# A change to a kernel

A Trainium2 kernel in raw Bass. Each change is traced through the code before it is run; then its result is given, and at the end why.

## The inputs

From the reference program:

~~~python
kernel_name = 'mk_conv_preact_d4_conv_nchw2048_r2_3e54d6'
~~~

The reference program's inputs, by name, type and shape:

~~~text
x: float32 [4, 1024, 32, 32]
L0_conv_cfc_w: float32 [1024, 3]
L0_conv_bn_w: float32 [1024]
L0_conv_bn_b: float32 [1024]
L1_conv_cfc_w: float32 [1024, 3]
L1_conv_bn_w: float32 [1024]
L1_conv_bn_b: float32 [1024]
L2_conv_cfc_w: float32 [1024, 3]
L2_conv_bn_w: float32 [1024]
L2_conv_bn_b: float32 [1024]
L3_conv_conv_w: float32 [1024, 1024, 1, 9]
L3_conv_conv_b: float32 [1024]
L3_conv_prelu_a: float32 []
~~~

## The kernel

This version passes the check below. Parts that the changes do not touch are left out, as marked.

~~~python
import concourse.bass as bass
from concourse import mybir
from contextlib import ExitStack
import itertools
def gated_norm_and_column_scan_kernel(nc, x_cols, w_t, gate_params, conv_bias, prelu_slope, out_cols):
    fp32 = mybir.dt.float32
    fp32r = mybir.dt.float32r
    bf16 = mybir.dt.bfloat16
    fp16 = mybir.dt.float16
    i32 = mybir.dt.int32
    ALU = mybir.AluOpType
    ACT = mybir.ActivationFunctionType
    AX = mybir.AxisListType
    P, CT, COLS, NH = x_cols.shape
    N = 4
    H = NH // N
    C = CT * P
    PIX = H * COLS
    LAYERS = gate_params.shape[1]
    GROUP = C // 32
    NSTAT = 3
    MEDIAN_RANK = C * NSTAT // 2 - 1
    GN_EPS = 1e-5
# ... lines 24 to 26 left out
    BN_DIV = 1.0 / (1.0 + 1e-5) ** 0.5
    HALF = C // 2
    STEPS = 2 * (COLS - 1)
# ... lines 30 to 35 left out
    TERMS = MARKED + 2
    VALUES = NSTAT * CT
    EACH = VALUES // SHARES // 2 * P
# ... lines 39 to 45 stand in the diff
            return ctx.enter_context(nc.sbuf_tensor(name, shape, dt))
        def pb(name, shape, dt=fp32):
            return ctx.enter_context(nc.psum_tensor(name, shape, dt))
        def sem(name):
            return ctx.enter_context(nc.semaphore(name))
        x_sb = sb("x_sb", [P, CT, COLS, NH])
# ... lines 52 to 61 left out
        a_scale = sb("a_scale", [P, N, CT])
        a_shift = sb("a_shift", [P, N, CT])
        g_scale = sb("g_scale", [P, N, CT])
        g_shift = sb("g_shift", [P, N, CT])
        bias = sb("bias", [P, CT])
        neg_bias = sb("neg_bias", [P, CT])
        slope = sb("slope", [P, 1])
        neg_slope = sb("neg_slope", [P, 1])
        scratch = ExitStack()
        def tmp(name, shape, dt=fp32):
            return scratch.enter_context(nc.sbuf_tensor(name, shape, dt))
        pilot = tmp("pilot", [P, N, CT])
        half_max = tmp("half_max", [P, 2, N, CT])
        last_max = tmp("last_max", [P, N])
# ... lines 76 to 78 left out
        cent = tmp("cent", [P, 1 + NSTAT, N, CT])
        grown = tmp("grown", [P, 2, N, CT])
        unit = tmp("unit", [P, N, NSTAT, CT])
        tall = tmp("tall", [P, N, NSTAT, CT])
        cube = tmp("cube", [P, N, NSTAT + 1, CT])
        below_flags = tmp("below_flags", [P, EACH], mybir.dt.uint8)
        params = tmp("params", [P, LAYERS, NSTAT + 2, CT])
# ... lines 86 to 105 left out
        rstd = tmp("rstd", [P, 2, N, CT])
        var = tmp("var", [P, 2, N, CT])
        t1 = tmp("t1", [P, 2, N, CT])
# ... lines 109 to 114 stand in the diff
        scaled = tmp("scaled", [P, N, CT])
        pulled = tmp("pulled", [P, N, CT])
        scratch.close()
# ... lines 118 to 135 left out
        ps_var = ps_second[:, 0:N * CT]
        ps_mid = ps_second[:, 64:64 + P]
        ps_med = ps_second[:, 256:256 + N]
        ps_lows = ps_second[:, 384:384 + N]
        ps_warm = ps_below[:, 0:512]
# ... lines 141 to 146 stand in the diff
        pairs_added = sem("pairs_added")
        pairs_read = sem("pairs_read")
        means_summed = sem("means_summed")
        pilot_ready = sem("pilot_ready")
# ... lines 151 to 156 stand in the diff
        w_hi_done = sem("w_hi_done")
        w_lo_done = sem("w_lo_done")
        dve_link = sem("dve_link")
# ... lines 160 to 164 left out
        unit_ready = sem("unit_ready")
# ... lines 166 to 212 left out
        def over_rows(v, cts=CT):
            return v[:, :, :].rearrange("p n c -> p c n").unsqueeze(3).broadcast_to([P, cts, N, H])
        def column(w, ct0=0, cts=CT):
            return x_sb[:, ct0:ct0 + cts, bass.ds(w, 1), :].rearrange("p c w m -> p c (w m)")
        def by_image(col):
# ... lines 218 to 223 stand in the diff
        ident_mean = pairs[:, 4 * C:4 * C + P]
        act_passes = 1 + N * CT
        def copies(k):
            pair = x_sb[:, k, COPY_COL:COPY_COL + 2, :].rearrange("p w m -> p (w m)")
            each = unit[:, :, k, :].rearrange("p n c -> p c n").unsqueeze(3).broadcast_to([P, CT, N, MARKS])
            return pair.rearrange("p (c n j) -> p c n j", n=N, j=MARKS), each
        def copied(t):
            return x_sb[:, t // 2, COPY_COL + t % 2, :]
        moves = stage[:, HALF:HALF + ROUNDS * TERMS].rearrange("p (k t) -> p k t", k=ROUNDS)
        moved = cells[:, 0:TERMS]
        last_moved = tall[:, :, :, :].rearrange("p n k c -> p (n k c)")[:, 0:2 * N * (MARKS + 1)]            .rearrange("p (u n j) -> p u n j", u=2, n=N)
        ps_halves = [ps_values[:, r * 512:r * 512 + EACH] for r in range(2)]
        act_signs = stage[:, 0:EACH // 2].bitcast(bf16)
        stage_col = stage[:, :].rearrange("p (c m) -> p c m", c=CT)
        @block.sync
# ... lines 239 to 248 stand in the diff
            sp.dma_start(stage_col, x_cols[:, :, COLS - 1, :]).then_inc(x_again, 16)
            with sp.Fori(0, COLS - 2) as b:
                w = COLS - 1 - b
                sp.compute_val(w)
                sp.wait_ge(out_ready, b + 1)
                sp.dma_start(stage_col, x_cols[:, :, bass.ds(w - 1, 1), :].rearrange("p c w m -> p c (w m)"))\
                    .then_inc(x_again, 16)
                sp.dma_start(out_cols[bass.ds(w, 1)].rearrange("w p (c m) -> p c (w m)", c=CT), column(w))\
                    .then_inc(out_stored, 16)
            sp.wait_ge(out_ready, COLS - 1)
            sp.dma_start(out_cols[1].rearrange("p (c m) -> p c m", c=CT), column(1)).then_inc(out_stored, 16)
            for q in range(4):
                pair = slice(2 * q, 2 * q + 2)
                sp.wait_ge(column_added, (STEPS - 1) * 4 + q + 5)
                sp.dma_start(out_cols[0].rearrange("p (c m) -> p c m", c=CT)[:, pair, :], column(0, 2 * q, 2))\
                    .then_inc(out_stored, 16)
            sp.wait_ge(out_stored, (COLS + 3) * 16)
        @block.gpsimd
        def _(pool):
# ... lines 268 to 327 left out
            for k in range(ROUNDS - 1):
                pool.tensor_scalar(moves[:, k, 0:MARKED].rearrange("p (n j) -> p n j", n=N),
                                   own[:, 0:N].unsqueeze(2).broadcast_to([P, N, MARKS]), STEP[k], 0.0,
# ... lines 331 to 360 stand in the diff
            pool.wait_ge(off_ready, 1)
            pool.tensor_tensor(off, off, cent[:, 1, :, :], ALU.add).then_inc(off_ready, 1)
            pool.wait_ge(off_ready, 2)
            pool.tensor_tensor(off_square, off, off, ALU.mult).then_inc(off_ready, 1)
            pool.wait_ge(consts_ready, CONSTS)
            w_thirds = iter(range(W_THIRDS))
            def split_low():
                for q in itertools.islice(w_thirds, 1):
# ... lines 369 to 374 stand in the diff
                pool.wait_ge(spread_high, layer + 1)
                split_low()
# ... lines 377 to 387 stand in the diff
            def plane_sum(plane, func, out, **affine):
                nonlocal passes
                if passes >= 2:
# ... lines 391 to 394 left out
            def plane_of(n, ct):
                return x_sb[:, ct, :, n * H:(n + 1) * H]
            for ct in range(CT):
                act.wait_ge(pilot_ready, ct + 1)
                act.activation(mean_div[:, :, ct], pilot[:, :, ct], ACT.Copy, scale=-PIX ** -0.5 / H).then_inc(act_shift_done, 1)
# ... lines 400 to 405 stand in the diff
            w_tiles = iter(range(CT))
            def split_high(count):
                for ct in itertools.islice(w_tiles, count):
                    act.wait_ge(w_loaded[ct], 16)
                    act.activation(w_hi[:, ct, :], w_raw[:, ct, :], ACT.Copy).then_inc(w_hi_done, 1)
            def count_signs(layer, k):
                with nc.allow_low_precision(reason="whole numbers up to 384 are exact in float16"):
                    act.activation(act_signs, ps_halves[0], ACT.Sign, bias=moves[:, k, MARKED:MARKED + 1], scale=-1.0,
# ... lines 414 to 417 left out
            for layer in range(LAYERS):
                act.wait_ge(unit_ready, 2 * layer + 1)
# ... lines 420 to 426 left out
                    act.wait_ge(act_counted, layer * ROUNDS + k)
                    count_signs(layer, k)
                act.wait_ge(logits_ready, layer + 1)
# ... lines 430 to 436 stand in the diff
                act.activation(act_buf[:, half], ps_prod[c if bank is None else bank][:, half], ACT.Copy)                    .then_inc(raw_copied, 1)
            def biased_sides(i, c, r):
                act.wait_ge(transposed, i * 4 + (2 * c + r + 1))
                for j in range(2):
                    ct = 4 * c + 2 * r + j
                    last = act.activation(act_buf[:, (2 * r + j) * P:(2 * r + j + 1) * P],
                                          ps_turn[r][:, j * P:(j + 1) * P], ACT.Identity,
                                          bias=bias[:, ct:ct + 1])
                last.then_inc(biased, 1)
                for j in range(2):
                    ct = 4 * c + 2 * r + j
                    last = act.activation(ps_below[:, r * 512 + j * P:r * 512 + (j + 1) * P],
                                          ps_turn[r][:, j * P:(j + 1) * P], ACT.Relu,
                                          bias=neg_bias[:, ct:ct + 1], scale=-1.0)
                last.then_inc(negated, 1)
# ... lines 452 to 469 left out
            for j in range(2):
                part = slice((2 + j) * P, (3 + j) * P)
                act.activation(act_buf[:, part], ps_prod[0][:, part], ACT.Copy).then_inc(raw_copied, 1)
            for j in range(2):
                act.wait_ge(transposed, final * 4 + 4 + j)
                act.activation(ps_below[:, 512 + j * P:512 + (j + 1) * P], ps_last_below[j], ACT.Relu,
                               bias=neg_bias[:, CT - 2 + j:CT - 1 + j], scale=-1.0).then_inc(negated, 1)
        @block.tensor
        def _(pe):
            def keep_warm(count, bank):
                for _ in range(count):
                    pe.matmul(bank[:, :], ones_bf[:, :], ones_bf[:, :].unsqueeze(1).broadcast_to([P, 4, P]), start=True, stop=True)
            pe.wait_ge(scale_ready, 1)
            for b in range(2):
                pe.wait_ge(x_loaded[0][b], 16)
                for w in range(b * COLS // 2, (b + 1) * COLS // 2):
                    last = pe.matmul(ps_sums[0], ident_mean, x_sb[:, 0, w, :], start=(w == 0), stop=(w == COLS - 1))
                last.then_inc(pairs_read, 1)
            added = 0
            for ct in range(1, CT):
                if ct >= 2:
                    pe.wait_ge(means_summed, ct - 1)
                for b in range(2):
                    parts = 2 if ct == CT - 1 and b == 1 else 1
                    for part in range(parts):
                        added += 1
                        pe.wait_ge(pairs_added, added)
                        for w in range(part * COLS // 8, COLS // 4 if part == parts - 1 else COLS // 8):
                            last = pe.matmul(ps_sums[ct % 2], ident_mean, pair_sums[:, ct % 2, b, w, :],
                                             start=(b == 0 and w == 0), stop=(b == 1 and w == COLS // 4 - 1))
                    last.then_inc(pairs_read, 1)
# ... lines 501 to 503 left out
            for layer in range(LAYERS + 1):
                pe.wait_ge(means_asked, layer + 1)
                if layer == 0:
                    pe.matmul(ps_means, group_ones[:, :], cent[:, 1, :, :].rearrange(flat), start=True, stop=True)\
                        .then_inc(means_given, 1)
                    keep_warm(2, ps_warm)
                    pe.wait_ge(vars_asked, 1)
                    pe.matmul(ps_var, group_ones[:, :], cent[:, 0, :, :].rearrange(flat), start=True, stop=True)\
                        .then_inc(vars_given, 1)
                else:
                    pe.matmul(ps_means, group_ones[:, :], gated_mean[:, :, :].rearrange(flat), start=False, stop=True)\
                        .then_inc(means_given, 1)
                    pe.wait_ge(vars_asked, layer + 1)
                    pe.matmul(ps_var, group_ones[:, :], grown[:, 0, :, :].rearrange(flat), start=True, stop=True)\
# ... lines 518 to 526 stand in the diff
                    elif t == 2:
                        pe.wait_ge(act_copied, layer + 1)
                    elif t == 4:
                        pe.wait_ge(pool_copied, layer + 1)
                    last = pe.transpose(ps_halves[t // NSTAT][:, t % NSTAT * P:(t % NSTAT + 1) * P], copied(t), ident[:, :])
                    if t == NSTAT - 1:
                        last.then_inc(spread_low, 1)
                last.then_inc(spread_high, 1)
                def over_lanes(counts, k):
                    return counts[:, k:k + 1].broadcast_to([P, P])
                for k in range(ROUNDS - 1):
                    keep_warm(4, ps_warm)
# ... lines 539 to 544 left out
                both = "p u n j -> p (u n j)"
                pe.matmul(ps_last, ones_bf[:, :], next_rank[:, :, :, :].rearrange(both), start=True, stop=False)
                firsts = ident[:, 0:MARKED].rearrange("p (n j) -> p n j", n=N)[:, :, 0]
                pe.wait_ge(thr_ready, layer * (ROUNDS - 1) + k)
                pe.matmul(ps_lows, moves[:, k, MARKED:MARKED + 1].broadcast_to([P, P]), firsts, start=True, stop=True)\
                    .then_inc(lows_given, 1)
                pe.wait_ge(act_counted, layer * ROUNDS + k + 1)
                pe.matmul(ps_last, over_lanes(balance, k), last_once[:, :, :, :].rearrange(both), start=False, stop=False)
                pe.wait_ge(dve_counted, layer * ROUNDS + k + 1)
                pe.matmul(ps_last, over_lanes(below, k), last_twice[:, :, :, :].rearrange(both), start=False, stop=True)\
                    .then_inc(floors_ready, 1)
                keep_warm(7, ps_warm)
                pe.wait_ge(tops_ready, layer + 1)
                pe.transpose(ps_mid[0:2 * N, 0:P], tops[:, :], ident[:, :]).then_inc(tops_turned, 1)
                keep_warm(1, ps_warm)
                pe.wait_ge(median_ready, layer + 1)
                pe.matmul(ps_med, middle[:, 0:1].broadcast_to([2 * N, P]), fold[:, :], start=True, stop=True)\
                    .then_inc(median_spread, 1)
                pe.matmul(ps_means, group_ones[:, :], cent[:, 1, :, :].rearrange(flat), start=True, stop=False)
                keep_warm(8, ps_warm)
            pe.wait_ge(w_lo_done, W_THIRDS)
            for _ in range(WARM_UPS):
                pe.matmul(ps_warm, w_hi[:, 0, 0:P], w_hi[:, 0, 0:HALF], start=True, stop=True)
            def unit_products(c, k, between=None, part=None, low=None):
                cols = slice(0, HALF) if part is None else slice(part * 256, part * 256 + 256)
                out = ps_prod[0 if part else c][:, cols]
                w_cols = slice(c * HALF + cols.start, c * HALF + cols.stop)
# ... lines 572 to 585 left out
            def turn(r, copies):
                pe.wait_ge(raw_copied, copies)
                for j in range(2):
                    q = 2 * r + j
                    last = pe.transpose(ps_turn[r][:, j * P:(j + 1) * P], act_buf[:, q * P:(q + 1) * P], ident[:, :])
                last.then_inc(transposed, 1)
            def scan_step(i):
# ... lines 593 to 602 left out
                for k in range(4, CT):
                    if k % 2 == 0:
                        pe.wait_ge(state_ready, i * 4 + (k // 2 + 1))
                    last = unit_products(0, k)
                last.then_inc(product_done, 1)
# ... lines 608 to 610 left out
                for k in range(4, CT):
                    last = unit_products(1, k)
                last.then_inc(product_done, 1)
            def first_step():
# ... lines 615 to 627 left out
                for k in range(6, CT):
                    last = unit_products(0, k)
                last.then_inc(product_done, 1)
# ... lines 631 to 633 left out
                for k in range(4, CT):
                    last = unit_products(1, k)
                last.then_inc(product_done, 1)
            def final_step(i):
# ... lines 638 to 647 left out
                for k in range(4, CT):
                    if k % 2 == 0:
                        pe.wait_ge(state_ready, i * 4 + (k // 2 + 1))
                    last = unit_products(0, k)
                last.then_inc(product_done, 1)
# ... lines 653 to 656 left out
                for k in range(6, CT):
                    last = unit_products(1, k, part=0)
                last.then_inc(product_done, 1)
# ... lines 660 to 662 left out
                for k in range(5, CT):
                    last = unit_products(1, k, part=1)
                last.then_inc(product_done, 1)
# ... lines 666 to 674 left out
        def _(dve):
            links = [0]
            def mark(ins):
                links[0] += 1
                ins.then_inc(dve_link, 1)
                return links[0]
            def after(count):
                dve.wait_ge(dve_link, count)
            def link(ins):
                after(mark(ins))
            unit_marks = [0]
            def root_seed(out, a):
                return mark(dve.tensor_scalar(out.bitcast(i32), a.bitcast(i32), -0.5, float(ROOT_SEED), ALU.mult, ALU.add))
            def root_ratio(v, u, a):
                return mark(dve.scalar_tensor_tensor(v, u, ROOT_SCALE, a, ALU.mult, ALU.mult))
            def root_quadratics(u, v):
                first = mark(dve.scalar_tensor_tensor(u, v, ROOT_FIRST[0], v, ALU.add, ALU.mult))
                return first, mark(dve.scalar_tensor_tensor(v, v, ROOT_SECOND[0], v, ALU.add, ALU.mult))
            def halfway(out, u, base):
                return dve.scalar_tensor_tensor(out, u, ROOT_FIRST[1], base, ALU.add, ALU.mult)
            def rooted(out, v, base):
                return dve.scalar_tensor_tensor(out, v, ROOT_SECOND[1], base, ALU.add, ALU.mult)
            group_var, plane_var = var[:, 0, :, :], var[:, 1, :, :]
            group_rstd, plane_rstd = rstd[:, 0, :, :], rstd[:, 1, :, :]
            def plane_tops(ct, cols, out):
                return dve.tensor_reduce(out, x_sb[:, ct, cols, :].rearrange("p w (n h) -> p n w h", n=N), AX.XY, ALU.max)
            def plane_pilot(ct):
                dve.tensor_reduce(pilot[:, :, ct], x_sb[:, ct, PILOT_COL, :].rearrange("p (n h) -> p n h", n=N), AX.X, ALU.add)\
                    .then_inc(pilot_ready, 1)
            def plane_means(ct):
                dve.wait_ge(pairs_read, 2 * ct + 2)
                return dve.tensor_reduce(cent[:, 1, :, ct], ps_sums[ct % 2].rearrange("p (n h) -> p n h", n=N), AX.X, ALU.add)
            for ct in range(CT):
                dve.wait_ge(x_loaded[ct][0], 16)
                plane_pilot(ct)
                plane_tops(ct, slice(0, COLS // 2), half_max[:, 0, :, ct])
# ... lines 711 to 734 stand in the diff
                dve.wait_ge(means_given, 1)
                means = ps_means.rearrange("p (n c) -> p n c", n=N)
                after(topped)
                dve.wait_ge(off_ready, 2)
                centred = mark(dve.tensor_tensor(cent[:, 1:3, :, :], cent[:, 1:3, :, :],
                                                 means.unsqueeze(1).broadcast_to([P, 2, N, CT]), ALU.subtract))
                dve.wait_ge(act_summed, act_passes)
                dve.wait_ge(off_ready, 3)
                raw = mark(dve.tensor_tensor(plane_var, squares_mean[:, :, :], off_square, ALU.subtract))
                after(centred)
                dve.tensor_tensor(t2[:, 0, :, :], cent[:, 1, :, :], cent[:, 1, :, :], ALU.mult)
                after(raw)
# ... lines 747 to 819 stand in the diff
                    dve.tensor_tensor(tall[:, :, 0:2, :].rearrange("p n k c -> p k n c"), cent[:, 1:3, :, :],
                                      group_rstd.unsqueeze(1).broadcast_to([P, 2, N, CT]), ALU.mult)
                else:
                    dve.tensor_tensor(scaled[:, :, :], a_scale[:, :, :], group_rstd, ALU.mult)
                after(squared)
                ratio = root_ratio(two, one, group_var)
                if more:
                    dve.tensor_tensor(tall[:, :, 2, :], cent[:, 3, :, :], group_rstd, ALU.mult)
                else:
                    dve.tensor_tensor(pulled[:, :, :], pull[:, :, :], group_rstd, ALU.mult)
                after(ratio)
                first, second = root_quadratics(one, two)
                after(first)
                if more:
                    begun = mark(halfway(tall[:, :, 0, :], one, tall[:, :, 0, :]))
                    next_begun = mark(halfway(tall[:, :, 1, :], one, tall[:, :, 1, :]))
                    after(max(begun, second))
                    unit_marks[0] = mark(rooted(unit[:, :, 0, :], two, tall[:, :, 0, :]))
                    after(next_begun)
                    rooted(unit[:, :, 1, :], two, tall[:, :, 1, :]).then_inc(unit_ready, 1)
                    begun = mark(halfway(tall[:, :, 2, :], one, tall[:, :, 2, :]))
                    after(unit_marks[0])
                    dve.tensor_copy(*copies(0)).then_inc(dve_copied, 1)
# ... lines 843 to 852 stand in the diff
                    after(max(begun, second))
# ... lines 854 to 859 stand in the diff
                for k in range(ROUNDS):
                    if k > 0:
                        dve.wait_ge(thr_ready, layer * (ROUNDS - 1) + k)
# ... lines 863 to 865 left out
                    if k < ROUNDS - 1:
                        if layer > 0 and k == 0:
                            dve.tensor_tensor(t1[:, 0, :, :], cent[:, 1, :, :], cent[:, 1, :, :], ALU.mult)
                        if layer > 0 and k == 1:
                            dve.scalar_tensor_tensor(t2[:, 0, :, :], cent[:, 3, :, :], (PIX - 1.0) / PIX,
                                                     cent[:, 3, :, :], ALU.mult, ALU.mult)
                        if layer > 0 and k == 2:
                            dve.tensor_tensor(cent[:, 0, :, :], t1[:, 0, :, :], t2[:, 0, :, :], ALU.add)
                        if k == 3:
                            dve.tensor_tensor(rooted_mean[:, :, :], cent[:, 1, :, :], group_rstd, ALU.mult)
# ... lines 876 to 880 left out
                link(dve.tensor_scalar(last_moves[:, :, :, MARKS], ps_lows.unsqueeze(1).broadcast_to([P, 2, N]),
                                       -STEP[-1], None, ALU.add))
                dve.wait_ge(floors_ready, layer + 1)
                link(dve.scalar_tensor_tensor(last_moved, ps_last.rearrange("p (u n j) -> p u n j", u=2, n=N),
                                              COUNT_LIMIT, last_moves[:, :, :, :], ALU.is_le, ALU.mult))
                link(dve.tensor_reduce(floors[:, :, :], last_moved, AX.X, ALU.add))
                each = values.unsqueeze(1).broadcast_to([P, 2, N, VALUES])
                link(dve.tensor_tensor(spread[:, :, :, :], each,
                                       floors[:, :, :].unsqueeze(3).broadcast_to([P, 2, N, VALUES]), ALU.is_lt))
                link(dve.scalar_tensor_tensor(spread[:, :, :, :], spread[:, :, :, :], -BIG, each,
                                              ALU.mult, ALU.subtract))
# ... lines 892 to 897 stand in the diff
            for layer in range(LAYERS):
# ... lines 899 to 912 stand in the diff
                dve.tensor_reduce(gate[:, :, :], cube[:, :, :, :].rearrange("p n k c -> p n c k"), AX.X, ALU.add)\
                    .then_inc(logits_ready, 1)
                dve.wait_ge(gates_ready, layer + 1)
            next_norm(LAYERS)
            def norm_column(w, count):
                dve.tensor_tensor(by_image(column(w)), by_image(column(w)), over_rows(g_scale), ALU.mult)\
                    .then_inc(norm_scaled, 1)
                dve.wait_ge(norm_scaled, count + 1)
# ... lines 921 to 926 left out
            def state_low(pair, ct0, nth):
                dve.wait_ge(hi_written, nth - 4)
                dve.tensor_tensor(s_lo[:, ct0:ct0 + 2, :], pair,
                                  s_hi[:, ct0:ct0 + 2, :].bitcast(fp32), ALU.subtract).then_inc(state_ready, 1)
            def last_pair(i, w):
                col = column(w, CT - 2, 2)
                above = stage_col[:, CT - 2:CT, :]
                for j in range(2):
                    dve.wait_ge(transposed, i * 4 + 4 + j)
                    dve.tensor_scalar(above[:, j, :], ps_last_above[j], bias[:, CT - 2 + j:CT - 1 + j], 0.0, ALU.add, ALU.max)\
# ... lines 937 to 942 left out
                dve.scalar_tensor_tensor(col, below, neg_slope[:, 0:1], col, ALU.mult, ALU.add).then_inc(column_added, 1)
            def scan_step(i, w, last=False):
                for c in range(2):
# ... lines 946 to 950 left out
                    def add_below(r):
# ... lines 952 to 955 left out
                        dve.scalar_tensor_tensor(col, below, neg_slope[:, 0:1], col, ALU.mult, ALU.add)\
# ... lines 957 to 960 left out
                    if last and c == 1:
# ... lines 962 to 964 left out
                    if not last:
# ... lines 966 to 970 left out
                    if not last:
                        state_high(column(w, 4 * c + 2, 2), 4 * c + 2, nth + 1)
                        state_low(column(w, 4 * c + 2, 2), 4 * c + 2, nth + 1)
            def gated_column(nth):
                dve.wait_ge(x_again, nth * 16)
                dve.tensor_tensor(by_image(stage_col), by_image(stage_col), over_rows(a_scale), ALU.mult)\
                    .then_inc(out_scaled, 1)
                dve.wait_ge(out_scaled, nth)
                dve.tensor_tensor(by_image(stage_col), by_image(stage_col), over_rows(a_shift), ALU.add)\
# ... lines 980 to 984 left out
            def first_state(ct0, cts, shifted, nth, high=None):
                part = slice(ct0, ct0 + cts)
                scale, shift = (v[:, :, part].rearrange("p n c -> p c n").unsqueeze(3)
                                .broadcast_to([P, cts, N, H]) for v in (g_scale, g_shift))
                link(dve.tensor_tensor(by_image(stage_col[:, part, :]), by_image(column(0, ct0, cts)), scale, ALU.mult))
# ... lines 990 to 995 left out
                return dve.tensor_tensor(s_lo[:, part, :], stage_col[:, part, :],
                                         s_hi[:, part, :].bitcast(fp32), ALU.subtract)
# ... lines 998 to 1009 left out
            link(dve.tensor_tensor(both_scale[:, :, :], g_scale[:, :, :], a_scale[:, :, :], ALU.add))
# ... lines 1011 to 1015 left out
            link(dve.tensor_tensor(both_shift[:, :, :], g_shift[:, :, :], a_shift[:, :, :], ALU.add))
# ... lines 1017 to 1019 left out
            with dve.Fori(3, COLS - 2) as i:
# ... lines 1021 to 1023 left out
            dve.wait_ge(norm_ready, COLS - 1)
            scan_step(COLS - 2, COLS - 1)
            gated_column(1)
            output_column(COLS - 1, 1, 4 * COLS)
            with dve.Fori(0, COLS - 2) as b:
                w = COLS - 2 - b
                dve.compute_val(w)
                scan_step(b + (COLS - 1), w)
                gated_column(b + 2)
                output_column(w, b + 2, (b + COLS) * 4 + 4)
            dve.wait_ge(first_gated, 1)
            scan_step(STEPS - 1, 0, last=True)
def kernel(x, L0_conv_cfc_w, L0_conv_bn_w, L0_conv_bn_b, L1_conv_cfc_w, L1_conv_bn_w, L1_conv_bn_b,
# ... lines 1037 to 1042 left out
    p, ct = 128, c // 128
    x_cols = np.ascontiguousarray(x.reshape(n, ct, p, h, w).transpose(2, 1, 4, 0, 3)).reshape(p, ct, w, n * h)
# ... lines 1045 to 1051 left out
    bias = np.ascontiguousarray(by_tile(L3_conv_conv_b)[:, 0, :])
    slope = np.asarray(L3_conv_prelu_a).reshape(1)
    nc = bacc.Bacc("TRN2", target_bir_lowering=False, num_devices=1)
    arrays = {"x_cols": x_cols, "w_t": w_t, "gates": gates, "conv_bias": bias, "prelu_slope": slope}
# ... lines 1056 to 1061 left out
~~~

## The check

Each version is built for the chip and then run in the instruction-level simulator with its race detector on. The run must end, and the outputs must be finite and agree with the reference within bounds. A version can fail by a data race, a semaphore race, a deadlock, NaN or inf, wrong values, a read of memory that it has not written, or a refusal by the build. The simulator fills memory that was never written with NaN and refuses most reads of bytes that still belong to an earlier tile.

## Change 1, to the kernel above

~~~diff
--- before.py
+++ after.py
@@ -39,7 +39,7 @@
     COUNT_LIMIT = 2 * MEDIAN_RANK + 0.5 - SHARES * EACH
     BIG = 1e30
     COPY_COL = COLS - 4
-    WARM_UPS = 12
+    WARM_UPS = 10
     ctx = ExitStack()
     with ctx:
         def sb(name, shape, dt=fp32):
@@ -109,6 +109,7 @@
         t2 = tmp("t2", [P, 2, N, CT])
         gate = tmp("gate", [P, N, CT])
         grow = tmp("grow", [P, N, CT])
+        shifted_by = tmp("shifted_by", [P, N, CT])
         rooted_mean = tmp("rooted_mean", [P, N, CT])
         gated_mean = tmp("gated_mean", [P, N, CT])
         pull = tmp("pull", [P, N, CT])
@@ -141,6 +142,7 @@
         ps_last_below = [ps_group[:, 0:P], ps_second[:, 0:P]]
         ps_last_above = [t[:, 0:P] for t in ps_turn]
         x_loaded = [[sem(f"x_loaded{ct}_{b}") for b in range(2)] for ct in range(CT)]
+        x_last_loaded = sem("x_last_loaded")
         act_summed = sem("act_summed")
         act_shift_done = sem("act_shift_done")
         scale_ready = sem("scale_ready")
@@ -151,6 +153,7 @@
         off_ready = sem("off_ready")
         params_loaded = sem("params_loaded")
         folded = sem("folded")
+        signs_ready = sem("signs_ready")
         masks_started = sem("masks_started")
         masks_ready = sem("masks_ready")
         w_loaded = [sem(f"w_loaded{ct}") for ct in range(CT)]
@@ -218,6 +221,7 @@
             return col.rearrange("p c (n h) -> p c n h", n=N)
         waste = [t[:, :].rearrange("p (w h) -> p w h", w=COLS) for t in (ps_prods, ps_turns)]
         PILOT_COL = COLS // 4
+        LAST_COL = 3 * COLS // 4
         off, off_square = apart[:, 0, :, :], apart[:, 1, :, :]
         ps_sums = [ps_below[:, r * 512:r * 512 + NH] for r in range(2)]
         pair_sums = pairs[:, 0:4 * C].rearrange("p (r b w m) -> p r b w m", r=2, b=2, w=COLS // 4)
@@ -239,10 +243,14 @@
         def _(sp):
             for ct in range(CT):
                 for b in range(2):
-                    cols = slice(b * COLS // 2, (b + 1) * COLS // 2)
+                    cols = slice(b * COLS // 2, LAST_COL if ct == CT - 1 and b == 1 else (b + 1) * COLS // 2)
                     sp.dma_start(x_sb[:, ct, cols, :], x_cols[:, ct, cols, :]).then_inc(x_loaded[ct][b], 16)
+            sp.dma_start(x_sb[:, CT - 1, LAST_COL:COLS, :], x_cols[:, CT - 1, LAST_COL:COLS, :]).then_inc(x_last_loaded, 16)
             for ct in range(CT):
                 sp.dma_start(w_raw[:, ct, :], w_t[:, ct, :]).then_inc(w_loaded[ct], 16)
+            sp.dma_start(params[:, :, :, :], gate_params).then_inc(params_loaded, 16)
+            sp.dma_start(bias[:, :], conv_bias).then_inc(params_loaded, 16)
+            sp.dma_start(slope[:, :], prelu_slope.partition_broadcast(P)).then_inc(params_loaded, 16)
             sp.wait_ge(spread_high, LAYERS)
             sp.dma_start(x_sb[:, :, COPY_COL:COLS, :], x_cols[:, :, COPY_COL:COLS, :]).then_inc(x_back, 16)
             sp.wait_ge(state_ready, 4)
@@ -331,30 +339,20 @@
                                    ALU.mult, ALU.add).then_inc(consts_ready, 1)
                 pool.tensor_scalar(moves[:, k, MARKED + 1:TERMS], places[:, 0:1], STEP[k + 1] - STEP[k], 0.0,
                                    ALU.mult, ALU.add).then_inc(consts_ready, 1)
-            def pair_add(ct, b, w0, count):
-                lower, upper = (slice(COLS // 4 * q + w0, COLS // 4 * q + w0 + count) for q in (2 * b, 2 * b + 1))
-                pool.tensor_tensor(pair_sums[:, ct % 2, b, w0:w0 + count, :], x_sb[:, ct, lower, :], x_sb[:, ct, upper, :],
-                                   ALU.add).then_inc(pairs_added, 1)
+            def pair_add(ct, b, w0, lower, upper, count):
+                pool.tensor_tensor(pair_sums[:, ct % 2, b, w0:w0 + count, :], x_sb[:, ct, lower:lower + count, :],
+                                   x_sb[:, ct, upper:upper + count, :], ALU.add).then_inc(pairs_added, 1)
             for ct in range(1, CT):
                 for b in range(2):
                     pool.wait_ge(x_loaded[ct][b], 16)
                     if ct >= 3:
                         pool.wait_ge(pairs_read, 2 * (ct - 2) + b + 1)
                     if ct == CT - 1 and b == 1:
-                        pair_add(ct, b, 0, COLS // 8)
-                        pair_add(ct, b, COLS // 8, COLS // 8)
+                        pair_add(ct, b, 0, COLS // 2, 5 * COLS // 8, COLS // 8)
+                        pool.wait_ge(x_last_loaded, 16)
+                        pair_add(ct, b, COLS // 8, LAST_COL, 7 * COLS // 8, COLS // 8)
                     else:
-                        pair_add(ct, b, 0, COLS // 4)
-            pool.wait_ge(params_loaded, 48)
-            pool.tensor_scalar(neg_bias[:, :], bias[:, :], -1.0, 0.0, ALU.mult, ALU.add).then_inc(folded, 1)
-            pool.tensor_scalar(neg_slope[:, :], slope[:, :], -1.0, 0.0, ALU.mult, ALU.add).then_inc(folded, 1)
-            for layer in range(LAYERS):
-                pool.tensor_scalar(params[:, layer, NSTAT, :], params[:, layer, NSTAT, :], BN_DIV, 0.0,
-                                   ALU.mult, ALU.add).then_inc(folded, 1)
-                pool.wait_ge(folded, 2 * layer + 3)
-                pool.tensor_tensor(params[:, layer, 0:NSTAT, :], params[:, layer, 0:NSTAT, :],
-                                   params[:, layer, NSTAT, :].unsqueeze(1).broadcast_to([P, NSTAT, CT]),
-                                   ALU.mult).then_inc(folded, 1)
+                        pair_add(ct, b, 0, b * COLS // 2, b * COLS // 2 + COLS // 4, COLS // 4)
             pool.wait_ge(pilot_ready, CT)
             pool.tensor_scalar(off, pilot[:, :, :], -1.0 / H, 0.0, ALU.mult, ALU.add).then_inc(off_ready, 1)
             pool.wait_ge(means_asked, 1)
@@ -369,6 +367,18 @@
                     pool.wait_ge(w_hi_done, q // 3 + 1)
                     pool.tensor_tensor(w_third(w_lo, q), w_third(w_raw, q), w_third(w_hi, q).bitcast(fp32), ALU.subtract)\
                         .then_inc(w_lo_done, 1)
+            def fold_params():
+                pool.wait_ge(params_loaded, 48)
+                for layer in range(LAYERS):
+                    pool.tensor_scalar(params[:, layer, NSTAT, :], params[:, layer, NSTAT, :], BN_DIV, 0.0,
+                                       ALU.mult, ALU.add).then_inc(folded, 1)
+                pool.tensor_scalar(neg_bias[:, :], bias[:, :], -1.0, 0.0, ALU.mult, ALU.add).then_inc(signs_ready, 1)
+                pool.tensor_scalar(neg_slope[:, :], slope[:, :], -1.0, 0.0, ALU.mult, ALU.add).then_inc(signs_ready, 1)
+                pool.wait_ge(folded, LAYERS)
+                for layer in range(LAYERS):
+                    pool.tensor_tensor(params[:, layer, 0:NSTAT, :], params[:, layer, 0:NSTAT, :],
+                                       params[:, layer, NSTAT, :].unsqueeze(1).broadcast_to([P, NSTAT, CT]),
+                                       ALU.mult).then_inc(folded, 1)
             for layer in range(LAYERS):
                 pool.wait_ge(unit_ready, 2 * layer + 2)
                 pool.tensor_copy(*copies(2)).then_inc(pool_copied, 1)
@@ -377,11 +387,10 @@
                 for k in range(1, ROUNDS):
                     pool.wait_ge(thr_ready, layer * (ROUNDS - 1) + k)
                     split_low()
+                if layer == 0:
+                    fold_params()
         @block.scalar
         def _(act):
-            act.dma_start(params[:, :, :, :], gate_params).then_inc(params_loaded, 16)
-            act.dma_start(bias[:, :], conv_bias).then_inc(params_loaded, 16)
-            act.dma_start(slope[:, :], prelu_slope.partition_broadcast(P)).then_inc(params_loaded, 16)
             act.wait_ge(masks_ready, 2)
             act.activation(ps_prods[0:2 * N, 0:1], ones[0:2 * N, 0:1], ACT.Sigmoid).then_inc(act_summed, 1)
             passes = 1
@@ -400,6 +409,8 @@
                 act.wait_ge(act_shift_done, ct + 1)
                 for b in range(2):
                     act.wait_ge(x_loaded[ct][b], 16)
+                if ct == CT - 1:
+                    act.wait_ge(x_last_loaded, 16)
                 for n in range(N):
                     plane_sum(plane_of(n, ct), ACT.Square, squares_mean[:, n, ct:ct + 1], scale=PIX ** -0.5,
                               bias=mean_div[:, n, ct:ct + 1])
@@ -430,7 +441,7 @@
                 act.activation(gate[:, :, :], gate[:, :, :], ACT.Sigmoid).then_inc(gates_ready, 1)
                 split_high(3)
             act.wait_ge(params_loaded, 48)
-            act.wait_ge(folded, 2)
+            act.wait_ge(signs_ready, 2)
             def copy_raw(i, c, r, bank=None):
                 half = slice(r * 256, r * 256 + 256)
                 act.wait_ge(column_added, i * 4 + (2 * c + r + 3))
@@ -518,9 +529,7 @@
                         .then_inc(vars_given, 1)
                 if layer == LAYERS:
                     break
-                if layer > 0:
-                    keep_warm(6, ps_warm)
-                keep_warm(8, ps_warm)
+                keep_warm(10 if layer > 0 else 8, ps_warm)
                 for t in range(2 * NSTAT):
                     if t == 0:
                         pe.wait_ge(dve_copied, layer + 1)
@@ -711,24 +720,21 @@
                 if ct > 0:
                     plane_means(ct - 1).then_inc(means_summed, 1)
                 dve.wait_ge(x_loaded[ct][1], 16)
-                last = plane_tops(ct, slice(COLS // 2, 7 * COLS // 8 if ct == CT - 1 else COLS), half_max[:, 1, :, ct])
-            link(last)
+                last = plane_tops(ct, slice(COLS // 2, LAST_COL if ct == CT - 1 else COLS), half_max[:, 1, :, ct])
+            lowered = mark(last)
+            dve.wait_ge(x_last_loaded, 16)
+            rest = mark(plane_tops(CT - 1, slice(LAST_COL, COLS), last_max[:, :]))
+            after(lowered)
             halves = mark(dve.tensor_tensor(cent[:, 2, :, :], half_max[:, 0, :, :], half_max[:, 1, :, :], ALU.max))
+            after(max(rest, halves))
+            topped = mark(dve.tensor_tensor(cent[:, 2, :, CT - 1], cent[:, 2, :, CT - 1], last_max[:, :], ALU.max))
             plane_means(CT - 1).then_inc(means_asked, 1)
-            rest = mark(plane_tops(CT - 1, slice(7 * COLS // 8, COLS), last_max[:, :]))
-            after(halves)
-            after(rest)
-            topped = mark(dve.tensor_tensor(cent[:, 2, :, CT - 1], cent[:, 2, :, CT - 1], last_max[:, :], ALU.max))
             def layer_constants():
                 dve.memset(a_scale[:, :, :], 1.0)
                 dve.memset(a_shift[:, :, :], 0.0)
                 dve.wait_ge(masks_ready, MASKS)
                 dve.wait_ge(consts_ready, CONSTS)
-                dve.wait_ge(params_loaded, 48)
-                dve.wait_ge(folded, 2 * LAYERS + 2)
                 added = mark(dve.tensor_tensor(fold[:, :], ident[0:2 * N, 0:N], ident[0:2 * N, N:2 * N], ALU.add))
-                dve.tensor_copy(cube[:, :, NSTAT, :],
-                                params[:, 0, NSTAT + 1, :].unsqueeze(1).broadcast_to([P, N, CT]))
                 after(added)
                 dve.tensor_scalar(fold[:, :], fold[:, :], -0.5, None, ALU.mult)
             def first_norm():
@@ -747,73 +753,86 @@
                 link(dve.tensor_scalar(plane_var, plane_var, PIX / (PIX - 1.0), 1e-30, ALU.mult, ALU.max))
                 dve.scalar_tensor_tensor(cent[:, 0, :, :], plane_var, (PIX - 1.0) / PIX, t2[:, 0, :, :],
                                          ALU.mult, ALU.add).then_inc(vars_asked, 1)
+                u, v, plane_u, plane_v = t1[:, 0, :, :], t2[:, 0, :, :], t1[:, 1, :, :], t2[:, 1, :, :]
+                plane_seeded = root_seed(plane_rstd, plane_var)
                 dve.tensor_scalar(pull[:, :, :], means, -1.0, None, ALU.mult)
-                layer_constants()
+                after(plane_seeded)
+                plane_squared = mark(dve.tensor_tensor(plane_u, plane_rstd, plane_rstd, ALU.mult))
+                dve.tensor_tensor(cent[:, 3, :, :], plane_var, plane_rstd, ALU.mult)
+                after(plane_squared)
+                plane_ratio = root_ratio(plane_v, plane_u, plane_var)
                 dve.wait_ge(vars_given, 1)
-                link(dve.tensor_scalar(group_var.rearrange("p n c -> p (n c)"), ps_var, GN_EPS, None, ALU.add))
-                both = "p a n c -> p (a n c)"
-                out, a, u, v = (t[:, :, :, :].rearrange(both) for t in (rstd, var, t1, t2))
-                after(root_seed(out, a))
-                squared = mark(dve.tensor_tensor(u, out, out, ALU.mult))
+                added = mark(dve.tensor_scalar(group_var.rearrange("p n c -> p (n c)"), ps_var, GN_EPS, None, ALU.add))
+                after(plane_ratio)
+                plane_first, plane_second = root_quadratics(plane_u, plane_v)
+                after(added)
+                seeded = root_seed(group_rstd, group_var)
+                after(plane_first)
+                plane_begun = mark(halfway(cent[:, 3, :, :], plane_u, cent[:, 3, :, :]))
+                after(seeded)
+                squared = mark(dve.tensor_tensor(u, group_rstd, group_rstd, ALU.mult))
                 dve.tensor_tensor(tall[:, :, 0:2, :].rearrange("p n k c -> p k n c"), cent[:, 1:3, :, :],
                                   group_rstd.unsqueeze(1).broadcast_to([P, 2, N, CT]), ALU.mult)
                 after(squared)
-                ratio = root_ratio(v, u, a)
-                dve.tensor_tensor(cent[:, 3, :, :], plane_var, plane_rstd, ALU.mult)
+                ratio = root_ratio(v, u, group_var)
+                plane_rooted = mark(rooted(cent[:, 3, :, :], plane_v, cent[:, 3, :, :]))
                 after(ratio)
                 first, second = root_quadratics(u, v)
                 after(first)
-                begun = mark(halfway(tall[:, :, 0, :], t1[:, 0, :, :], tall[:, :, 0, :]))
-                next_begun = mark(halfway(tall[:, :, 1, :], t1[:, 0, :, :], tall[:, :, 1, :]))
-                plane_begun = mark(halfway(cent[:, 3, :, :], t1[:, 1, :, :], cent[:, 3, :, :]))
+                begun = mark(halfway(tall[:, :, 0, :], u, tall[:, :, 0, :]))
+                next_begun = mark(halfway(tall[:, :, 1, :], u, tall[:, :, 1, :]))
                 after(max(begun, second))
-                unit_marks[0] = mark(rooted(unit[:, :, 0, :], t2[:, 0, :, :], tall[:, :, 0, :]))
-                group_begun = mark(halfway(group_rstd, t1[:, 0, :, :], group_rstd))
+                unit_marks[0] = mark(rooted(unit[:, :, 0, :], v, tall[:, :, 0, :]))
                 after(next_begun)
-                rooted(unit[:, :, 1, :], t2[:, 0, :, :], tall[:, :, 1, :]).then_inc(unit_ready, 1)
-                after(max(plane_begun, group_begun))
-                rooted(cent[:, 3, :, :], t2[:, 1, :, :], cent[:, 3, :, :])
-                link(rooted(group_rstd, t2[:, 0, :, :], group_rstd))
-                dve.tensor_tensor(unit[:, :, 2, :], cent[:, 3, :, :], group_rstd, ALU.mult).then_inc(unit_ready, 1)
+                rooted(unit[:, :, 1, :], v, tall[:, :, 1, :]).then_inc(unit_ready, 1)
+                group_begun = mark(halfway(group_rstd, u, group_rstd))
                 after(unit_marks[0])
                 dve.tensor_copy(*copies(0)).then_inc(dve_copied, 1)
+                after(group_begun)
+                link(rooted(group_rstd, v, group_rstd))
+                dve.tensor_tensor(unit[:, :, 2, :], cent[:, 3, :, :], group_rstd, ALU.mult).then_inc(unit_ready, 1)
+                layer_constants()
             def next_norm(layer):
                 by_two = grow[:, :, :].unsqueeze(1).broadcast_to([P, 2, N, CT])
                 more = layer < LAYERS
                 dve.tensor_tensor(gated_mean[:, :, :], gate[:, :, :], rooted_mean[:, :, :], ALU.mult).then_inc(means_asked, 1)
                 link(dve.tensor_tensor(grow[:, :, :], gate[:, :, :], group_rstd, ALU.mult))
                 done = mark(dve.scalar_tensor_tensor(grown[:, 0, :, :], grow[:, :, :], 1.0, cent[:, 0, :, :], ALU.add, ALU.mult))
-                dve.tensor_tensor(pulled[:, :, :], pull[:, :, :], grow[:, :, :], ALU.mult)
+                pulled_by = pulled if more else shifted_by
+                dve.tensor_tensor(pulled_by[:, :, :], pull[:, :, :], grow[:, :, :], ALU.mult)
                 after(done)
                 dve.scalar_tensor_tensor(grown[:, 0, :, :], grow[:, :, :], 1.0, grown[:, 0, :, :], ALU.add, ALU.mult)\
                     .then_inc(vars_asked, 1)
-                if more:
-                    dve.scalar_tensor_tensor(grown[:, 1, :, :], grow[:, :, :], 1.0, cent[:, 1, :, :], ALU.add, ALU.mult)
-                shrunk = mark(dve.tensor_tensor(scaled[:, :, :], a_scale[:, :, :], grow[:, :, :], ALU.mult))
-                if more:
-                    dve.scalar_tensor_tensor(cent[:, 2:4, :, :], by_two, 1.0, cent[:, 2:4, :, :], ALU.add, ALU.mult)
                 dve.wait_ge(means_given, layer + 1)
                 squares, means = (t.rearrange("p (n c) -> p n c", n=N) for t in (ps_var, ps_means))
                 one, two = t1[:, 0, :, :], t2[:, 0, :, :]
                 done = mark(dve.tensor_scalar(two, means, 1.0, None, ALU.mult))
-                after(shrunk)
-                dve.tensor_tensor(pull[:, :, :], pull[:, :, :], pulled[:, :, :], ALU.add)
+                if more:
+                    unshifted = mark(dve.scalar_tensor_tensor(grown[:, 1, :, :], grow[:, :, :], 1.0, cent[:, 1, :, :],
+                                                              ALU.add, ALU.mult))
+                else:
+                    pulling = mark(dve.tensor_tensor(pull[:, :, :], pull[:, :, :], shifted_by[:, :, :], ALU.add))
                 after(done)
                 done = mark(dve.scalar_tensor_tensor(one, two, -1.0, two, ALU.mult, ALU.mult))
+                shrunk = mark(dve.tensor_tensor(scaled[:, :, :], a_scale[:, :, :], grow[:, :, :], ALU.mult))
                 if more:
-                    dve.tensor_tensor(cent[:, 1, :, :], grown[:, 1, :, :], means, ALU.subtract)
-                else:
-                    dve.tensor_tensor(a_scale[:, :, :], a_scale[:, :, :], scaled[:, :, :], ALU.add)
+                    dve.scalar_tensor_tensor(cent[:, 2:4, :, :], by_two, 1.0, cent[:, 2:4, :, :], ALU.add, ALU.mult)
                 after(done)
                 dve.wait_ge(vars_given, layer + 1)
                 done = mark(dve.scalar_tensor_tensor(group_var, one, GN_EPS, squares, ALU.add, ALU.add))
                 if more:
+                    after(unshifted)
+                    dve.tensor_tensor(cent[:, 1, :, :], grown[:, 1, :, :], means, ALU.subtract)
+                else:
+                    after(shrunk)
+                    dve.tensor_tensor(a_scale[:, :, :], a_scale[:, :, :], scaled[:, :, :], ALU.add)
+                after(done)
+                done = root_seed(group_rstd, group_var)
+                if more:
                     dve.tensor_tensor(cent[:, 2, :, :], cent[:, 2, :, :], means, ALU.subtract)
                 else:
-                    dve.tensor_tensor(a_shift[:, :, :], a_shift[:, :, :], pulled[:, :, :], ALU.add)
-                after(done)
-                done = root_seed(group_rstd, group_var)
-                dve.tensor_tensor(pull[:, :, :], pull[:, :, :], means, ALU.subtract)
+                    after(pulling)
+                    dve.tensor_tensor(pull[:, :, :], pull[:, :, :], means, ALU.subtract)
                 after(done)
                 squared = mark(dve.tensor_tensor(one, group_rstd, group_rstd, ALU.mult))
                 if more:
@@ -843,10 +862,12 @@
                     after(begun)
                     rooted(unit[:, :, 2, :], two, tall[:, :, 2, :]).then_inc(unit_ready, 1)
                     group_begun = mark(halfway(group_rstd, one, group_rstd))
+                    pulling = mark(dve.tensor_tensor(pull[:, :, :], pull[:, :, :], pulled[:, :, :], ALU.add))
                     dve.tensor_tensor(a_scale[:, :, :], a_scale[:, :, :], scaled[:, :, :], ALU.add)
                     dve.tensor_tensor(a_shift[:, :, :], a_shift[:, :, :], pulled[:, :, :], ALU.add)
-                    after(group_begun)
-                    link(rooted(group_rstd, two, group_rstd))
+                    after(max(group_begun, pulling))
+                    rooted(group_rstd, two, group_rstd)
+                    dve.tensor_tensor(pull[:, :, :], pull[:, :, :], means, ALU.subtract)
                 else:
                     begun = mark(halfway(scaled[:, :, :], one, scaled[:, :, :]))
                     next_begun = mark(halfway(pulled[:, :, :], one, pulled[:, :, :]))
@@ -854,6 +875,7 @@
                     rooted(g_scale[:, :, :], two, scaled[:, :, :])
                     after(next_begun)
                     link(rooted(g_shift[:, :, :], two, pulled[:, :, :]))
+                    dve.tensor_tensor(a_shift[:, :, :], a_shift[:, :, :], shifted_by[:, :, :], ALU.add)
             def median(layer):
                 values = unit[:, :, :, :].rearrange("p n k c -> p n (k c)")
                 dve.wait_ge(spread_high, layer + 1)
@@ -892,6 +914,9 @@
                 dve.tensor_reduce(tops[:, :].rearrange("p (u n) -> p u n", u=2),
                                   spread[:, :, :, :], AX.X, ALU.max)\
                     .then_inc(tops_ready, 1)
+                dve.wait_ge(params_loaded, 48)
+                dve.tensor_copy(cube[:, :, NSTAT, :],
+                                params[:, layer, NSTAT + 1, :].unsqueeze(1).broadcast_to([P, N, CT]))
                 dve.wait_ge(tops_turned, layer + 1)
                 dve.tensor_reduce(middle[:, :], ps_mid[0:2 * N, 0:P], AX.X, ALU.max).then_inc(median_ready, 1)
                 dve.wait_ge(median_spread, layer + 1)
@@ -899,14 +924,13 @@
                 if layer == 0:
                     first_norm()
                 else:
-                    dve.tensor_copy(cube[:, :, NSTAT, :],
-                                    params[:, layer, NSTAT + 1, :].unsqueeze(1).broadcast_to([P, N, CT]))
                     next_norm(layer)
                 median(layer)
                 flat = "p n k c -> p n (k c)"
                 link(dve.tensor_tensor(tall[:, :, :, :].rearrange(flat), unit[:, :, :, :].rearrange(flat),
                                        ps_med.unsqueeze(2).broadcast_to([P, N, VALUES]), ALU.subtract))
                 dve.tensor_tensor(cube[:, :, 0:NSTAT, :], tall[:, :, :, :], tall[:, :, :, :], ALU.mult)
+                dve.wait_ge(folded, 2 * LAYERS)
                 weights = params[:, layer, 0:NSTAT, :].unsqueeze(1).broadcast_to([P, N, NSTAT, CT])
                 link(dve.tensor_tensor(tall[:, :, :, :], tall[:, :, :, :], weights, ALU.mult))
                 link(dve.tensor_tensor(cube[:, :, 0:NSTAT, :], cube[:, :, 0:NSTAT, :], tall[:, :, :, :], ALU.mult))
~~~

### Trace

1. Hunks in order.
 - `WARM_UPS` 12 to 10: warm-up matmul count.
 - `shifted_by` [P, N, CT]: new scratch tile, 128 bytes per partition if N*CT = 32 fp32.
 - New semaphores `x_last_loaded`, `signs_ready`; `LAST_COL = 3*COLS//4`.
 - SP: the last half-plane load is split in two; the three parameter loads move from ACT to SP.
 - Pool: `pair_add` takes explicit columns; folding moves into `fold_params()` after layer 0's rounds.
 - ACT: waits on `x_last_loaded` and `signs_ready`; its DMA starts go.
 - PE: `keep_warm` 6+8 becomes 10.
 - DVE: plane tops, `first_norm`, `next_norm`, bias copy into `cube`, wait on `folded`.

2. Loads. For ct = 7 (C = 1024 if CT = 8), b = 1 the slice is COLS/2 to LAST_COL, and the rest increments `x_last_loaded` by 16. Readers of the final quarter of plane 7: the ACT squares (wait added), Pool's second part (wait added), DVE's `last_max` (wait added), PE through `pairs_added`. PE's direct read is plane 0 only. `copies(k)` writes `x_sb[:, k, COPY_COL...]` for k = 0..2, so not plane 7. `x_loaded[ct][b]` still gets one DMA each.

3. Pair sums. The old code paired quarters 2 and 3: w0 in 0..COLS/4, lower COLS/2+w, upper 3COLS/4+w. The new first part pairs COLS/2.. with 5COLS/8.., writing w 0..COLS/8; the second pairs 3COLS/4.. with 7COLS/8... Every column of the half is added once, and PE sums all w. With COLS = 32: 16-19 with 20-23, 24-27 with 28-31. Part one stays below LAST_COL = 24. The general branch gives b*COLS/2 and b*COLS/2+COLS/4, as before. Increment count is unchanged.

4. DVE tops. Is `cent[:, 2, :, CT-1]` ordered? `lowered` marks the last lower-half reduce; `rest` then writes `last_max`; `after(lowered)` precedes `halves`; `after(max(rest, halves))` precedes `topped`. The marks are cumulative in-order counts, and `lowered` being complete covers the earlier reduces on the in-order engine. `plane_means(CT-1)` then waits `pairs_read` 16. `first_norm` does `after(topped)` with `topped` returned in scope. The `cent[:,1]` means: the last increments `means_asked`, not dve_link. `centred` reads `cent[:,1]` after waiting `means_given` 1, which follows PE's wait on `means_asked` 1. That closes it.

5. Fold. `folded` now counts LAYERS scalings, then LAYERS products: total 2*LAYERS. `pool.wait_ge(folded, LAYERS)` can be met only by all the scalings. `neg_bias` and `neg_slope` move to `signs_ready`, two increments; ACT waits for 2. The DVE scan also reads `neg_slope`; it works on ACT's `negated` results, which come after ACT's wait on `signs_ready`. DVE's wait on the fold, `folded` >= 2*LAYERS, sits before the weights read.

6. Deadlock question: does Pool reach `fold_params` before DVE's layer-0 wait needs it? Pool in layer 0 waits `unit_ready` 2, then rounds wait `thr_ready` up to ROUNDS-1, all produced before the median ends; `spread_high` 1 is given by PE. `split_low` waits `w_hi_done` up to q//3+1. ACT runs `split_high` in places before gates and after; those before the first gate are in partly left-out lines. In layer 0 Pool does one `split_low` for `spread_high` and ROUNDS-1 for the rounds. If a `split_low` in layer 0 needed a w_hi made only after `logits_ready` 1 (`split_high(3)` following the Sigmoid), DVE's `folded` wait would close a cycle: Pool waits ACT, ACT waits DVE, DVE waits Pool. The number needed is roughly ROUNDS or so thirds, q up to ROUNDS-1, w_hi tile (ROUNDS-1)//3+1. ACT's lines 420 to 426, before its rounds, are omitted and may hold another `split_high`. Nothing shown establishes the cycle.

7. The same dependency in more detail: the printed lines show that `split_low()` takes one third per call and that the layer loop ends with the rounds, followed in layer 0 by `fold_params()`. ACT's `w_tiles` has CT entries and `split_high(3)` ends each layer, so with two layers at most 6 come from there; CT = 8 leaves at least 2 split elsewhere, before the last `logits_ready`. The printed lines leave their position open, but it fits tiles split in the early part.

8. Params loads on SP. DVE reads `params[:, layer, NSTAT+1]`, a row the fold never writes (it touches NSTAT and 0:NSTAT), after `params_loaded` 48, three DMAs on one semaphore waited in full. `tmp` aliasing: `scratch.close()` releases the scratch so later tiles may overlay it, in the left-out lines 118 to 135. The passing code loaded `params` and folded it early; now it is live from load through the last layer as before, so its lifetime end is unchanged.
 `cube[:, :, NSTAT]` is written after `tops_ready` in each layer; its former reader, the gate reduce of the preceding layer, is earlier on DVE and separated by `gates_ready`. The reader of the new copy comes after several `link`s, which wait for a later count; in-order completion covers the copy.

9. `shifted_by` aliasing: in the last `next_norm(LAYERS)` it is written, then read by `pull` += and by `a_shift` +=. Where is it overlaid? It is scratch, inserted before `rooted_mean`, so the later tiles `rooted_mean`, `gated_mean`, `pull`, `scaled`, `pulled` shift by 128 bytes. Overlay writers after close are `s_hi` and such, left out, so cannot be placed. The final `shifted_by` read, by the `a_shift` add, is followed by in-order DVE links, the first of them in `first_state`.

10. `first_norm`. `plane_var` is linked before `root_seed(plane_rstd)`. `t2[:,0]` was read by the `vars_asked` op; `v` = t2[:,0] is rewritten by `root_ratio` after `after(squared)`, later than it. `plane_u` = t1[:,1], `plane_v` = t2[:,1] are free. `cent[:,3] = plane_var*plane_rstd` precedes `plane_ratio`, waited before halfway. `after(plane_first)` covers plane_u; `rooted(cent[:,3])` comes after `after(seeded)`, a mark later than plane_second, but `plane_begun`? It is marked after `seeded`; `after(squared)` follows and `squared` is later than `plane_begun`. Closed. `plane_rooted` < first marks; the `unit[:, :, 2]` product follows a link. `tall` write is before `ratio`: `after(ratio)` and `after(first)` cover it. `group_begun` writes group_rstd while `tall` read it earlier: done.
 `first_norm` `unit_ready` order: second increment is the unit 2 product, after `dve_copied`. Pool waits 2. ACT's 1 is met by unit 1. `layer_constants` moves after; its `a_scale` and `fold` are used later; `fold` is read by PE after `median_ready`, produced later by DVE.

11. `next_norm` with more. `pulled` read by `pull` add and `a_shift` add; written after `grow` link. `pulling` marked, then `after(max(...))`, then `pull -= means` with means = `ps_means` in PSUM. Does PE rewrite `ps_means` meanwhile? PE's next write is the `start=True` matmul to ps_means after `median_ready` layer+1, from DVE later than this read; ordering holds. The final `rooted(group_rstd)` lost its `link`. Its reader is `rooted_mean` at k == 3, past several rounds whose `thr_ready` waits and counting intervene; PE/Pool depend on DVE counted increments issued later. The `by_two` update of `cent[:,2:4]`, formerly before, is followed by `cent[:, 2] -= means` after `after(done)` where `done` is group_var, later than it. `cent[:,1]` after `unshifted`. `scaled` into `a_scale` after many waits.

12. Else path: `a_scale` after `shrunk`; `pull -= means` after `pulling`; then `pulled`/`scaled` are written by the omitted-from-diff lines from `pull` and `a_scale`; `pulled = pull*group_rstd` comes after `after(squared)`, a later mark. This replaces the old dual use of `pulled`, which `shifted_by` now keeps for `a_shift`.

13. PE bank conflict: DVE reads of `ps_means` late in `next_norm` against writes into the same bank (ps_group's others). `keep_warm` uses ps_warm in ps_below, a different tensor. After the norm PE does transposes to ps_values, and `ps_last` is in a left-out place, written after `dve_copied` and the rounds. If it shared ps_group's bank, its first matmul waits on `thr_ready` values reached after the first counts, which DVE issues after the read.

14. Weighing: the riskiest new access is the late `ps_means` read, closed by `median_ready`, with the `folded` wait next, whose possible cycle through `w_hi_done` no printed line completes. The forecast is that the version passes.

Verdict before the run: it passes the check (chance of passing: 74 in 100).

### Result

The version failed with a data race.

~~~text
RaceCondition: Single-core race (core 0)
READ(cent) without proper synchronization with prior op WRITE(cent) which is DVE instruction #111, but this READ is only synchronized with DVE instructions through #110.
Prior Instruction I-1784 : DVE TensorTensor out=[dt.float32@cent_set+64:[[128, 128], [1, 32]]] in=[dt.float32@cent_set+64:[[128, 128], [1, 32]], dt.float32@ps_group_set+32:[[512, 128], [1, 32]]] op=AluOpType.subtract 
Current Instruction I-1787 : DVE TensorTensor out=[dt.float32@tall_set:[[96, 128], [8, 2], [24, 4], [1, 8]]] in=[dt.float32@cent_set+32:[[128, 128], [1, 64]], dt.float32@rstd_set:[[64, 128], [0, 2], [1, 32]]] op=AluOpType.mult 
~~~

## Trying a fix

In the `more` branch of `next_norm`, the subtract into `cent[:, 2, :, :]` (`cent_set+64`, I-1784) is DVE #111. The change moved it behind `done = root_seed(group_rstd, group_var)`, which is #110. The next `after(done)` therefore covers only #110, and the `tall[:, :, 0:2, :]` multiply (I-1787), which reads 64 elements from `cent_set+32`, may overtake the write. Program order alone is not a wait. The repair can make `after(done)` count the subtract; marking it suffices and also covers the earlier seed. A sibling slip stands in the `else` branch: `pulling` reads `shifted_by`, written after the mark waited by `after(done)`; `means_given` follows only the earlier `means_asked`. Waiting there for the mark of `two`, issued after `shifted_by`, closes it.

~~~diff
--- before.py
+++ after.py
@@ -812,4 +812,5 @@
                                                               ALU.add, ALU.mult))
                 else:
+                    after(done)
                     pulling = mark(dve.tensor_tensor(pull[:, :, :], pull[:, :, :], shifted_by[:, :, :], ALU.add))
                 after(done)
@@ -830,5 +831,5 @@
                 done = root_seed(group_rstd, group_var)
                 if more:
-                    dve.tensor_tensor(cent[:, 2, :, :], cent[:, 2, :, :], means, ALU.subtract)
+                    done = mark(dve.tensor_tensor(cent[:, 2, :, :], cent[:, 2, :, :], means, ALU.subtract))
                 else:
                     after(pulling)
~~~

The wait before `squared` now reaches the subtract, so the `tall` multiply finds `cent[:, 2]` complete. In the last norm, `pulling` starts after `two`, hence after the `shifted_by` write. The extra `dve_link` increment comes through `mark`, so later counts shift with it, and both waits name earlier DVE work, so no cycle arises. The remaining risk is the overlay of scratch in left-out lines and the late code that the first run never reached; passing is likely. Chance of passing: 82 in 100.

The patched version failed with a data race.

~~~text
PsumBankConflict: PSUM bank conflict (core 0): PE WRITE(ps_group) and the earlier DVE READ(ps_group) both use PSUM bank 6, partitions 0-31, and nothing orders them: the earlier instruction is DVE instruction #130 and engine PE is only synchronized with DVE instructions through #124. Two engines may not access one 2048-byte PSUM bank within the same 32-partition quadrant at the same time, reads included and whether or not their bytes overlap (here partitions 0-127 on DVE and 0-127 on PE): the bank is one single-ported RAM per partition and the hardware does not arbitrate. On trn2 the NEFF runs to completion and NRT reports TRAINIUM_NC_ERROR_TYPE_PSUM_COLLISION (NRT_EXEC_COMPLETED_WITH_ERR, code 1004), a colliding read can return corrupted data and a colliding Activation or DVE write is mostly dropped; measured for every pairing of a PE write, an Activation read or write and a DVE read or write in one block, clean across quadrants and across banks. Order the two with a semaphore wait, or put them on different banks. (neuron-cc's scheduler fences such pairs, in a pass concourse does not
~~~

### A second try, on top of the first

The `cent` race is gone; another fault that it hid now shows. DVE #130 reads `ps_group`. Counting on from the subtract at #111, `rooted(unit[:, :, 2, :], ...)` is #124 and the late `pull` subtract, which reads `means`, is #130. PE reaches its write knowing DVE only through #124, likely by way of `unit_ready` and `pool_copied`; the write itself probably stands in left-out lines 539 to 544. The message is cut at its end. Step 13 looked at this bank but trusted later counts, and `median_ready` orders only the printed `ps_means` matmul. The change moved the read behind #124. The repair can read `means` earlier: subtracting beside the `cent[:, 2]` update works, since `pulled` was already computed from the old `pull`, and adding `pulled` may stay late.

~~~diff
--- before.py
+++ after.py
@@ -831,4 +831,5 @@
                 done = root_seed(group_rstd, group_var)
                 if more:
+                    dve.tensor_tensor(pull[:, :, :], pull[:, :, :], means, ALU.subtract)
                     done = mark(dve.tensor_tensor(cent[:, 2, :, :], cent[:, 2, :, :], means, ALU.subtract))
                 else:
@@ -869,5 +870,4 @@
                     after(max(group_begun, pulling))
                     rooted(group_rstd, two, group_rstd)
-                    dve.tensor_tensor(pull[:, :, :], pull[:, :, :], means, ALU.subtract)
                 else:
                     begun = mark(halfway(scaled[:, :, :], one, scaled[:, :, :]))
~~~

Every DVE read of `ps_group` in the `more` branch now precedes #124's successor, so the order PE already has covers it. `after(done)` completes the subtract before `pulling` adds, and no mark count changes. Only the rounding order of `pull` differs, which should stay within the bounds. What remains is the last norm, the parameter fold and the scratch overlay, none of which the shown failures have confirmed. Chance of passing: 80 in 100.

The patched version passed the check.

The pass confirms that the unmarked `cent` write and the late `ps_group` read were faults and are cured; the patched version was not run on a chip. Which PE write collided stays a guess at left-out lines. No run tested the extra `after(done)` for `shifted_by` alone, but by the printed lines no other wait before `pulling` reaches that write. Given up are the late place of the `pull` subtract, the freedom of `squared` to start before the `cent` subtract is complete and, in the last norm, that of `pulling` to start before `two` is.

## Why change 1 failed

On DVE a same-engine read needs a wait that reaches its writer, or an explicit drain between them; before the change the seed's later mark covered the subtract. By the Trainium skill (VectorE page) the DRAIN that follows every DVE op by itself does not make such a read safe, but one intervening DVE op removed staleness where measured. `squared` intervenes, so harm is unlikely.

Two engines may not use one PSUM bank and quadrant at once (its PSUM page). Before the change, the `pull` subtract preceded the `unit` products.

The trace in hindsight. Step 11 checks what the moved `cent[:, 2]` subtract reads, and stops. Who reads its result was never asked. Writing the marks in order would have shown it: seed, subtract, wait for seed, `squared`, read. Step 12 did that for the other branch, where `pulled` reads `pull` only after `after(squared)`, and closed it rightly; but it did not ask which wait covers the `shifted_by` write before `pulling`.

Step 14 named the late `ps_means` read as riskiest, and it was the second fault. It was called closed by `median_ready`, which answers only for the next write of `ps_means`, one slice of `ps_group`. The rule goes by bank and quadrant, so every earlier PE write into `ps_group`'s bank had to be ordered too. Step 13 raised the bank, but rested on a `thr_ready` wait for `ps_last`, whose place in the bank no printed line gives. The one printed `thr_ready` wait of PE also stands after the first `ps_last` matmul, not before it.

The possible cycle of steps 6 and 7 did not appear: the patched version ran to its end with the moved fold unchanged. Step 7 counts with two layers, though the printed code gives only `gate_params.shape[1]`. Step 4 calls the reduce that `lowered` marks a lower-half reduce; it covers `COLS // 2` to `LAST_COL`, the first part of the upper half, and the ordering drawn from it still holds. Step 2 says that PE directly reads plane 0 only; through `copied(t)` it also reads planes 1 and 2, which changes nothing for plane 7.

To carry over. When a reordering moves an unmarked write past the marked instruction whose count later readers wait for, find each later reader or writer of those bytes and check that some wait between the two reaches the write, through its own mark, a later one or another engine's count. When it moves a PSUM read later, check that every access of another engine to that bank and quadrant, reads included, is ordered with it, not only the next write of the same slice.
